# A change to a kernel

A Trainium2 kernel in Tile. Each change is traced through the code before it is run; then its result is given, and at the end why.

## The inputs

From the reference program:

~~~python
kernel_name = 'mk_flamingo_gated_d1_seqx_r4_b375f2'
~~~

The reference program's inputs, by name, type and shape:

~~~text
x: float32 [4, 512, 512]
ctx_1024: float32 [4, 512, 256]
g_xattn: float32 [1]
g_ffn: float32 [1]
L0_xattn_in_proj_w: float32 [512, 256]
L0_xattn_conv_w: float32 [512, 4]
L0_xattn_conv_b: float32 [512]
L0_xattn_x_proj_w: float32 [48, 512]
L0_xattn_dt_proj_w: float32 [512, 16]
L0_xattn_dt_proj_b: float32 [512]
L0_xattn_A_log: float32 [512, 16]
L0_xattn_D: float32 [512]
L0_ffn_W1: float32 [7, 512, 512]
L0_ffn_Wg: float32 [7, 512, 512]
L0_ffn_W2: float32 [7, 512, 512]
L0_ffn_Ws1: float32 [512, 512]
L0_ffn_Wsg: float32 [512, 512]
L0_ffn_Ws2: float32 [512, 512]
L0_ffn_gate_w: float32 [512, 7]
L0_ffn_gate_b: float32 [7]
L0_ffn_biases: float32 [7]
~~~

## The kernel

This version passes the check below. Parts that the changes do not touch are left out, as marked.

~~~python
from contextlib import ExitStack
import concourse.bass as bass
import concourse.tile as tile
from concourse import mybir
from concourse.bass import ts
from concourse.masks import make_identity
from concourse._compat import with_exitstack
F32 = mybir.dt.float32
AF = mybir.ActivationFunctionType
ALU = mybir.AluOpType
AX = mybir.AxisListType
PSUM = bass.MemoryType.PSUM
DRAM = bass.MemoryType.DRAM
P = 128
NS = 16
DR = 16
DCONV = 4
NE = 7
TOPK = 3
EPS = 1e-5
NG = 2
I32 = mybir.dt.int32
CW, CB, DTB, DD, AL = 0, 4, 5, 6, 7
NPAR = 7 + NS
NW = NE + 1
# ... lines 26 to 45 left out
):
    nc = tc.nc
    B, L, D = x.shape
    NC = D // P
    NK = ctxT.shape[1] // P
    NX = DR + 2 * NS
    CHUNKS = [(b, 0, NC) for b in range(B)]
    n_full = lambda nt: nt * TOPK + 1
    n_slot = lambda nt: (nt * P * TOPK + NE * (P - 1)) // P
    NSLOT = n_slot(NC)
    const = ctx.enter_context(tc.tile_pool(name="const", bufs=1))
    one = ctx.enter_context(tc.tile_pool(name="one", bufs=1))
    two = ctx.enter_context(tc.tile_pool(name="two", bufs=2))
    store = ctx.enter_context(tc.tile_pool(name="store", bufs=1, space=DRAM))
    wpool = ctx.enter_context(tc.tile_pool(name="weights", bufs=2))
    small = ctx.enter_context(tc.tile_pool(name="small", bufs=2))
    dram = ctx.enter_context(tc.tile_pool(name="dram", bufs=2, space=DRAM))
    ps_h = ctx.enter_context(tc.tile_pool(name="ps_h", bufs=1, space=PSUM))
    ps_o = ctx.enter_context(tc.tile_pool(name="ps_o", bufs=1, space=PSUM))
    ps_t = ctx.enter_context(tc.tile_pool(name="ps_t", bufs=2, space=PSUM))
    ps_s = ctx.enter_context(tc.tile_pool(name="ps_s", bufs=1, space=PSUM))
    ps_a = ctx.enter_context(tc.tile_pool(name="ps_a", bufs=2, space=PSUM))
    ctx.enter_context(tc.manual_schedule())
    in_w = const.tile([P, NK, D], F32, tag="in_w", name="in_w")
    nc.sync.dma_start(in_w, in_wT.rearrange("(k p) e -> p k e", p=P))
    homes = [const.tile([P, NC, L], F32, tag=f"home{k}", name=f"home{k}") for k in range(5)]
    def load_ctx(b):
        if b == 1:
            cT = homes[4][:, 0:NK, :]
        else:
            cT = one.tile([P, NK, L], F32, tag="cT", name=f"cT_{b}")
        nc.sync.dma_start(cT, ctxT[b].rearrange("(k p) l -> p k l", p=P))
        return cT
    def load_x(b):
        xx = two.tile([P, NC, D], F32, tag="xx", name=f"xx_{b}")
        nc.sync.dma_start(xx, x[b].rearrange("(c p) d -> p c d", p=P))
        return xx
    ctxs, xxs = {0: load_ctx(0)}, {}
    pr = const.tile([P, NC, NPAR], F32, tag="pr", name="pr")
    nc.sync.dma_start(pr, par)
    x_w = const.tile([P, NC, NX], F32, tag="x_w", name="x_w")
    nc.sync.dma_start(x_w, x_wT.rearrange("(c p) k -> p c k", p=P))
    dt_w = const.tile([DR, D], F32, tag="dt_w", name="dt_w")
    nc.sync.dma_start(dt_w, dt_wT)
    gs = const.tile([P, 2], F32, tag="gs", name="gs")
    nc.sync.dma_start(gs, g.to_broadcast([P, 2]))
    ctxs[1] = load_ctx(1)
    xxs[0] = load_x(0)
    gw = const.tile([P, NC, NE], F32, tag="gw", name="gw")
    nc.sync.dma_start(gw, gate_w.rearrange("(c p) e -> p c e", p=P))
    gb = const.tile([NE, 1], F32, tag="gb", name="gb")
    nc.sync.dma_start(gb, gate_bb[:, 0:NE].rearrange("o e -> e o"))
    bias = const.tile([P, NE], F32, tag="bias", name="bias")
    nc.sync.dma_start(bias, gate_bb[:, NE : 2 * NE].to_broadcast([P, NE]))
    between = const.tile([P, 1], F32, tag="between", name="between")
    mhalf = const.tile([P, NC], F32, tag="mhalf", name="mhalf")
    nc.gpsimd.memset(mhalf, -0.5)
    ident = const.tile([P, P], F32, tag="ident", name="ident")
    make_identity(nc, ident)
    tie = const.tile([P, NE, NE], F32, tag="tie", name="tie")
# ... lines 106 to 108 left out
    before = const.tile([P, P], F32, tag="before", name="before")
    nc.gpsimd.memset(before, 1.0)
    nc.gpsimd.affine_select(
        before, before, pattern=[[1, P]], compare_op=ALU.is_gt, fill=0.0, base=0, channel_multiplier=-1
    )
    every = const.tile([P, P], F32, tag="every", name="every")
    nc.gpsimd.memset(every, 1.0)
    full_at = const.tile([P, NC], F32, tag="full_at", name="full_at")
    nc.gpsimd.iota(full_at, pattern=[[P, NC]], base=0, channel_multiplier=0,
                   allow_small_or_imprecise_dtypes=True)
    slot_no = const.tile([P, NSLOT], F32, tag="slot_no", name="slot_no")
    nc.gpsimd.iota(slot_no, pattern=[[1, NSLOT]], base=0, channel_multiplier=0,
                   allow_small_or_imprecise_dtypes=True)
    choice = const.tile([P, TOPK], F32, tag="choice", name="choice")
    nc.gpsimd.iota(choice, pattern=[[1, TOPK]], base=0, channel_multiplier=0,
                   allow_small_or_imprecise_dtypes=True)
    xs = [store.tile([NSLOT * P, D + NW], F32, tag=f"xs{k}", name=f"xs{k}") for k in range(2)]
    acc = store.tile([P + B * L, D], F32, tag="acc", name="acc")
    empty = two.tile([P, D + NW], F32, tag="xt", bufs=4, name="empty")
# ... lines 128 to 130 left out
    expert_no = const.tile([P, NE], F32, tag="expert_no", name="expert_no")
    nc.gpsimd.iota(expert_no, pattern=[[1, NE]], base=0, channel_multiplier=0,
                   allow_small_or_imprecise_dtypes=True)
    def clear():
        nc.sync.dma_start(acc[0:P, :], empty[:, 0:D])
        for dst in xs:
            for i in range(0, NSLOT, 6):
                k = min(6, NSLOT - i)
                nc.sync.dma_start(
                    dst[i * P : (i + k) * P, :].rearrange("(i p) d -> p i d", p=P),
                    empty.unsqueeze(1).to_broadcast([P, k, D + NW]),
                )
                yield
    tg = const.tile([P, 2], F32, tag="tg", name="tg")
    nc.scalar.activation(tg, gs, AF.Tanh)
    a_neg = const.tile([P, NC, NS], F32, tag="a_neg", name="a_neg")
    nc.scalar.activation(a_neg, pr[:, :, AL : AL + NS], AF.Exp)
    nc.vector.tensor_scalar(a_neg, a_neg, -1.0, None, ALU.mult)
    ALL = ((ps_s, "s"), (ps_h, "p1"), (ps_t, "pt"), (ps_h, "p2"), (ps_t, "pt"), (ps_o, "po"))
    SOME = ((ps_s, "s"), (ps_t, "pt"), (ps_o, "po"), (ps_t, "pt"))
    banks = ALL
    n_spare = 0
    def spare(name):
        nonlocal n_spare
        n_spare += 1
        pool, tag = banks[n_spare % len(banks)]
        return pool.tile([P, L], F32, tag=tag, name=name)
    def stats(st, mv, xx, c):
        nc.vector.bn_stats(st[:, c, :], xx[:, c, :])
        nc.vector.bn_aggr(mv[:, c, :], st[:, c, :])
    def row_scale(mv, what):
        n = mv.shape[1]
        ve = small.tile([P, n], F32, tag="ve", name=f"ve_{what}")
        nc.vector.tensor_scalar(ve, mv[:, :, 1], EPS, None, ALU.add)
        rstd = small.tile([P, n], F32, tag=f"rstd{what[0]}", name=f"rstd_{what}")
        nc.gpsimd.tensor_tensor(rstd, ve, mhalf[:, 0:n], ALU.pow)
        return rstd
    class Layer:
        def __init__(self, b, u, delta, y):
            self.b, self.u, self.delta, self.y = b, u, delta, y
            self.pin, self.pdt, self.z, self.ln = {}, {}, {}, {}
            self.n_rest = self.n_soft = self.n_du = self.n_mul = 0
            self.bcs, self.hs = {}, {}
        def in_proj(self, c, bank=None):
            cT = ctxs[self.b]
            self.pin[c] = bank or spare(f"pin_{self.b}_{c}")
            for k in range(NK):
                nc.tensor.matmul(
                    self.pin[c], in_w[:, k, ts(c, P)], cT[:, k, :], start=(k == 0), stop=(k == NK - 1)
                )
        def conv(self, c):
            pin = self.pin.pop(c)
            xc = self.u[:, c, :]
            last = CW + DCONV - 1
            nc.scalar.activation(
                xc, pin, AF.Identity, bias=pr[:, c, CB : CB + 1], scale=pr[:, c, last : last + 1]
            )
            for k in range(1, DCONV):
                nc.vector.scalar_tensor_tensor(
                    xc[:, k:], pin[:, 0 : L - k], pr[:, c, last - k : last - k + 1], xc[:, k:],
                    ALU.mult, ALU.add,
                )
        def silu(self, c):
            nc.scalar.activation(self.u[:, c, :], self.u[:, c, :], AF.Silu)
        def x_proj(self):
            self.pxd = spare(f"pxd_{self.b}")
            for c in range(NC):
                nc.tensor.matmul(
                    self.pxd[:NX, :], x_w[:, c, :], self.u[:, c, :], start=(c == 0), stop=(c == NC - 1)
                )
        def rows_out(self):
            self.xd = one.tile([NX, L], F32, tag="xd", name=f"xd_{self.b}")
            nc.scalar.copy(self.xd, self.pxd[:NX, :])
            self.rows = dram.tile([2, NS, L], F32, tag="rows", name=f"rows_{self.b}")
            nc.scalar.dma_start(self.rows.rearrange("k n l -> (k n) l"), self.xd[DR:NX, :])
        def load_bc(self, g0):
            bc = two.tile([P, 2, NG, L], F32, tag="bc", name=f"bc_{self.b}_{g0}")
            nc.sync.dma_start(bc, self.rows[:, g0 : g0 + NG, :].partition_broadcast(P))
            self.bcs[g0] = bc
        def dt_proj(self, c):
            self.pdt[c] = spare(f"pdt_{self.b}_{c}")
            nc.tensor.matmul(self.pdt[c], dt_w[:, ts(c, P)], self.xd[0:DR, :], start=True, stop=True)
        def abs_relu(self, c, by_vector=False):
            dtb = pr[:, c, DTB : DTB + 1]
            self.z[c] = two.tile([P, L], F32, tag="z", bufs=NC, name=f"z_{self.b}_{c}")
            pdt = self.pdt.pop(c)
            nc.scalar.activation(self.delta[:, c, :], pdt, AF.Relu, bias=dtb)
            self.by_vector = by_vector
            if by_vector:
                nc.vector.scalar_tensor_tensor(
                    self.z[c], self.delta[:, c, :], 2.0, pdt, ALU.mult, ALU.subtract
                )
            else:
                nc.scalar.activation(self.z[c], pdt, AF.Abs, bias=dtb)
        def exp(self, c):
            bias = pr[:, c, DTB : DTB + 1] if self.by_vector else 0.0
            nc.scalar.activation(self.z[c], self.z[c], AF.Exp, scale=-1.0, bias=bias)
        def log(self, c, own):
            if own:
                self.ln[c] = two.tile([P, L], F32, tag="t", bufs=3, name=f"ln_{self.b}_{c}")
            else:
                self.ln[c] = self.y[:, c, :]
            nc.scalar.activation(self.ln[c], self.z[c], AF.Ln, bias=1.0)
        def rest_of_z(self, c):
            assert c == self.n_rest
            self.n_rest += 1
            z = self.z[c]
            w = two.tile([P, L], F32, tag="t", bufs=3, name=f"w_{self.b}_{c}")
            nc.vector.tensor_scalar(w, z, 1.0, None, ALU.add)
            nc.vector.scalar_tensor_tensor(z, w, 1.0, z, ALU.subtract, ALU.subtract)
        def soft(self, c):
            if self.n_rest == c:
                self.rest_of_z(c)
            assert c == self.n_soft
            self.n_soft += 1
            z, ln = self.z.pop(c), self.ln.pop(c)
            nc.vector.tensor_tensor(z, ln, z, ALU.subtract)
            nc.vector.tensor_tensor(self.delta[:, c, :], self.delta[:, c, :], z, ALU.add)
        def d_u(self, c):
            assert c == self.n_du
            self.n_du += 1
            nc.scalar.activation(self.y[:, c, :], self.u[:, c, :], AF.Copy, scale=pr[:, c, DD : DD + 1])
        def mul(self, c):
            assert c == self.n_mul
            self.n_mul += 1
            if self.n_du == c:
                self.d_u(c)
            nc.vector.tensor_tensor(self.u[:, c, :], self.u[:, c, :], self.delta[:, c, :], ALU.mult)
    layers = {0: Layer(0, homes[0], homes[1], homes[2]), 1: Layer(1, homes[3], homes[4], homes[1])}
    loop_done, shared_done = set(), set()
    later = []
    def flush():
        while later:
            later.pop(0)()
    def ahead(ly):
        for c in range(NC):
            ly.in_proj(c)
            yield 0.0
            ly.conv(c)
            later.append(lambda c=c: ly.silu(c))
            yield 2.3
        flush()
        yield 0.0
        yield from ahead_delta(ly)
        for c0 in range(0, NC, 2):
            for c in range(c0, c0 + 2):
                ly.log(c, own=True)
            yield 0.0
            for c in range(c0, c0 + 2):
                ly.soft(c)
                yield 2.5
    def ahead_delta(ly):
        ly.x_proj()
        yield 0.0
        ly.rows_out()
        yield 0.0
        for c in range(NC):
            if c > 0:
                ly.abs_relu(c - 1)
            ly.dt_proj(c)
            yield 0.0
        ly.abs_relu(NC - 1)
        for c in range(NC):
            ly.exp(c)
        yield 0.0
    def front():
# ... lines 297 to 314 left out
        l1.in_proj(2, ps_a.tile([P, L], F32, tag="da", name="pin_1_2"))
        l1.in_proj(3, ps_s.tile([P, L], F32, tag="s", name="pin_1_3"))
# ... lines 317 to 329 left out
    def norm_x(b, c=None):
        if b not in normed_x:
            st = small.tile([P, NC, 6], F32, tag="st", name=f"st_z_{b}")
            mv = small.tile([P, NC, 2], F32, tag="mvz", name=f"mv_z_{b}")
            normed_x[b] = [st, mv]
        st, mv = normed_x[b]
        for k in range(NC) if c is None else [c]:
            stats(st, mv, xxs[b], k)
        if c is None or c == NC - 1:
            normed_x[b] = mv, row_scale(mv, f"z_{b}")
    def silus_x(b):
        mv, rstd = normed_x.pop(b)
        nmr = small.tile([P, NC], F32, tag="nmr", name=f"nmr_{b}")
        nc.vector.scalar_tensor_tensor(nmr, mv[:, :, 0], -1.0, rstd, ALU.mult, ALU.mult)
        sz = one.tile([P, NC, D + NW], F32, tag="xn", name=f"sz_{b}")
        szs = [sz[:, k, 0:L] for k in range(NC)]
        def silu_x(k):
            nc.scalar.activation(
                szs[k], xxs[b][:, k, :], AF.Silu, bias=nmr[:, k : k + 1], scale=rstd[:, k : k + 1]
            )
# ... lines 350 to 352 left out
    def loop(b, sums):
        ly = layers[b]
        u, delta, y = ly.u, ly.delta, ly.y
        if b > 0 and b + 1 < B:
            layers[b + 1] = Layer(b + 1, layers[b - 1].u, layers[b - 1].y, layers[b].delta)
        nxt = layers.get(b + 1)
        todo = iter(())
        if b == 0:
            todo = ahead_delta(nxt)
        elif nxt is not None:
            todo = ahead(nxt)
        szs = None
        steps = [(g0, c) for g0 in range(0, NS, NG) for c in range(NC)]
        def gate(c):
            total = y[:, c, :] if sums is None else sums[c]
            nc.vector.tensor_tensor(y[:, c, :], total, szs[c], ALU.mult)
        def finish(n, h):
# ... lines 370 to 377 left out
            if sums is None:
                if b - 1 in shared_done:
                    cost += next(todo, 0.0)
                if nxt is not None and g0 + NG == NS and 0 < c <= nxt.n_du:
                    nxt.mul(c - 1)
                    cost += 0.7
# ... lines 384 to 396 left out
            return cost
        def ready(layer, n):
            g0, c = steps[n]
            cost = 0.0
            if g0 == 0 and layer.n_soft == c:
                layer.soft(c)
                cost += 1.4
            if g0 == 0 and layer.n_mul == c:
                layer.mul(c)
                cost += 0.7
            return cost
        def product(layer, n):
            g0, c = steps[n]
            h = two.tile([P, NG, L], F32, tag="h", name=f"h_{layer.b}_{g0}_{c}")
            nc.gpsimd.tensor_tensor(
                h, layer.bcs[g0][:, 0], layer.u[:, c, :].unsqueeze(1).to_broadcast([P, NG, L]), ALU.mult
            )
            layer.hs[n] = h
        def decay(n, j):
            g0, c = steps[n]
            da = ps_a.tile([P, L], F32, tag="da", name=f"da_{b}_{g0}_{c}_{j}")
            nc.scalar.activation(da, delta[:, c, :], AF.Exp, scale=a_neg[:, c, g0 + j : g0 + j + 1])
            return da
        last = len(steps) - 1
        h_before = None
        for n, (g0, c) in enumerate(steps):
# ... lines 423 to 425 left out
            if n not in ly.hs:
                cost += ready(ly, n)
                product(ly, n)
            das = []
            if b == 0:
                das = [decay(n, j) for j in range(NG)]
            if n < last:
                cost += ready(ly, n + 1)
            if sums is not None and g0 == 0:
                nc.tensor.matmul(sums[c], ident, y[:, c, :], start=True, stop=False)
            h = ly.hs.pop(n)
            for j in range(NG):
                da = das[j] if das else decay(n, j)
                nc.vector.tensor_tensor_scan(h[:, j, :], da, h[:, j, :], 0.0, ALU.mult, ALU.add)
            if n < last:
                product(ly, n + 1)
            elif nxt is not None and nxt.n_mul > 0:
                product(nxt, 0)
            if b == 0 and g0 == 0:
                if c == 0:
# ... lines 446 to 470 left out
        cost = finish(last, h_before)
        gate(NC - 1)
        if b == 0:
            cost += ready(nxt, 0)
            product(nxt, 0)
        loop_done.add(b)
        for d in todo:
            cost += d
        yield cost + (2.0 if sums is not None else 2.7)
    def ssm(sums):
        for b in range(B):
            yield from loop(b, sums if b == 0 else None)
    held, routed = {}, {}
    def post(q):
        b, t0, nt = CHUNKS[q]
        y, xx = layers[b].y, xxs[b]
        st = small.tile([P, nt, 6], F32, tag="st", name=f"st_f_{q}")
        mv = small.tile([P, nt, 2], F32, tag="mvf", name=f"mv_f_{q}")
        for t in range(nt):
            pt = spare(f"pt_{q}_{t}")
            for c in range(NC):
                nc.tensor.transpose(pt[:, ts(c, P)], y[:, c, ts(t0 + t, P)], ident)
            x_t = xx[:, t0 + t, :]
            nc.vector.scalar_tensor_tensor(x_t, pt, tg[:, 0:1], x_t, ALU.mult, ALU.add)
            nc.vector.bn_stats(st[:, t, :], x_t)
            nc.vector.bn_aggr(mv[:, t, :], st[:, t, :])
            yield 1.7, 1.7
        rstd = row_scale(mv, f"f_{q}")
        xnT = layers[b].u[:, :, 0 : nt * P]
        xns = one.tile([P, NC, D + NW], F32, tag="xn", name=f"xn_{q}")
        yield 1.5, 1.5, True
        for t in range(nt):
            xn = xns[:, t, 0:D]
            nc.vector.tensor_scalar(
                xn, xx[:, t0 + t, :], mv[:, t, 0:1], rstd[:, t : t + 1], ALU.subtract, ALU.mult
            )
            pn = spare(f"pn_{q}_{t}").rearrange("p (c q) -> p c q", c=NC)
            for c in range(NC):
                nc.tensor.transpose(pn[:, c, :], xn[:, ts(c, P)], ident)
            nc.scalar.copy(xnT[:, :, ts(t, P)], pn)
            yield 1.0, 1.0
        nc.gpsimd.iota(
            xns[:, 0:nt, D + NE], pattern=[[P, nt]], base=P + b * L + t0 * P, channel_multiplier=1,
            allow_small_or_imprecise_dtypes=True,
        )
        normed[q] = xnT, xns
    normed = {}
    def route(q):
        _, _, nt = CHUNKS[q]
        M, slots = nt * P, n_slot(nt)
        xnT, xns = normed.pop(q)
# ... lines 522 to 524 left out
        lg = two.tile([P, L], F32, tag="t", bufs=3, name=f"lg_{q}")
# ... lines 526 to 531 left out
        def tile_(name, shape):
            return small.tile([P, *shape], F32, tag=name, name=f"{name}_{q}")
        def over_t(ap):
            return ap.unsqueeze(1).to_broadcast([P, nt, NE])
        def over_e(ap):
            return ap.unsqueeze(2).to_broadcast([P, nt, NE])
# ... lines 538 to 540 left out
        nc.vector.tensor_tensor(pb, pg, over_e(s), ALU.subtract)
        nc.scalar.activation(pb, pb, AF.Exp)
        s2 = tile_("s2", [nt])
        nc.vector.tensor_reduce(s2, pb, AX.X, ALU.add)
        nc.vector.reciprocal(s2, s2)
        nc.vector.tensor_tensor(pb, pb, over_e(s2), ALU.mult)
# ... lines 547 to 552 left out
        be = bp.unsqueeze(3).to_broadcast(full)
# ... lines 554 to 592 left out
        tiles = tile_("tiles", [NE])
# ... lines 594 to 597 left out
        pos = tile_("pos", [nt, NE])
# ... lines 599 to 606 left out
        place = small.tile([P, nt, TOPK], I32, tag="place", name=f"place_{q}")
# ... lines 608 to 617 left out
        table = small.tile([P, slots + 1], I32, tag="table", name=f"table_{q}")
# ... lines 619 to 630 left out
    class Weights:
        def __init__(self, what, src):
            self.what, self.src, self.t = what, src, {}
        def load(self, k, into=None):
            t = into or wpool.tile([P, NC, D], F32, tag=f"w{k}", name=f"w{k}_{self.what}")
            nc.sync.dma_start(t, self.src(k))
            self.t[k] = t
    def shared_weights(q):
        return Weights(f"s{q}", lambda k: (ws1, wsg, ws2)[k].rearrange("(c p) h -> p c h", p=P))
    def tile_weights(q, i, table):
        e = nc.values_load(
            table[0:1, i : i + 1], engines=[mybir.EngineType.SP], min_val=0, max_val=NE - 1,
            skip_runtime_bounds_check_because="a count of comparisons, cut off at NE - 1",
        )
        return Weights(
            f"{q}_{i}", lambda k: (w1, wg, w2)[k][bass.ds(e, 1)].rearrange("o (c p) h -> p (o c) h", p=P)
        )
    def turn(src, what):
        pt = ps_t.tile([P, NC, P], F32, tag="pt", name=f"pt_{what}")
        for c in range(NC):
            nc.tensor.transpose(pt[:, c, :], src[:, ts(c, P)], ident)
        return pt
    def turned(pt, what):
        t = two.tile([P, NC, P], F32, tag="turned", bufs=3, name=f"turned_{what}")
        nc.scalar.copy(t, pt)
        return t
    def mm(pool, tag, name, lhs, rhs, n=D):
        p = pool.tile([P, D], F32, tag=tag, name=name)
        for c in range(NC):
            nc.tensor.matmul(p[:, 0:n], lhs(c), rhs(c), start=(c == 0), stop=(c == NC - 1))
        return p
    def rows_in(q, i):
        xt = two.tile([P, D + NW], F32, tag="xt", bufs=4, name=f"xt_{q}_{i}")[:, 0:D]
        nc.sync.dma_start(xt, xs[q % 2][ts(i, P), 0:D])
        return xt
    def slot_rows(q, expert):
        b, _, nt = CHUNKS[q]
        slots = n_slot(nt)
        ex = small.tile([P, slots, NW], F32, tag="ex", name=f"ex_{q}")
        nc.sync.dma_start(ex, xs[q % 2][0 : slots * P, D : D + NW].rearrange("(i p) c -> p i c", p=P))
        yield
        of = small.tile([P, slots, NE], F32, tag="of", name=f"of_{q}")
        nc.vector.tensor_tensor(
            of,
            expert.unsqueeze(2).to_broadcast([P, slots, NE]),
            expert_no.unsqueeze(1).to_broadcast([P, slots, NE]),
            ALU.is_equal,
        )
        nc.vector.tensor_tensor(of, of, ex[:, :, 0:NE], ALU.mult)
        weight = small.tile([P, slots], F32, tag="weight", name=f"weight_{q}")
        nc.vector.tensor_reduce(weight, of, AX.X, ALU.add)
        nc.vector.scalar_tensor_tensor(weight, ex[:, :, NE], P + b * L - 0.5, weight, ALU.is_gt, ALU.mult)
        row = small.tile([P, slots], I32, tag="row", name=f"row_{q}")
        nc.vector.tensor_copy(row, ex[:, :, NE])
        yield weight, row
    def out_scaled(q, i, po):
        yo = two.tile([P, D], F32, tag="yo", bufs=3, name=f"yo_{q}_{i}")
        nc.scalar.activation(yo, po, AF.Copy, scale=slot_of[q][0][:, i : i + 1])
        return yo
    def add_rows(q, i, yo):
        nc.gpsimd.indirect_dma_start(
            acc, bass.IndirectOffsetOnAxis(ap=slot_of[q][1][:, i : i + 1], axis=0), yo, None,
            compute_op=ALU.add,
        )
    def rows_done(b):
        for t in range(NC):
            nc.sync.dma_start(out[b, ts(t, P), :], acc[P + b * L + t * P : P + b * L + (t + 1) * P, :])
    slot_of = {}
    def rest(q, i, table, n, into):
        with tc.If(n > i):
            what = f"{q}_{i}"
            w = tile_weights(q, i, table)
            for k in range(3):
                w.load(k, into[k])
            xT = turned(turn(rows_in(q, i), f"x_{what}"), f"x_{what}")
            p1 = mm(ps_h, "p1", f"p1_{what}", lambda c: xT[:, c, :], lambda c: w.t[0][:, c, :])
            p2 = mm(ps_h, "p2", f"p2_{what}", lambda c: xT[:, c, :], lambda c: w.t[1][:, c, :])
            h = two.tile([P, D], F32, tag="sg", name=f"h_{what}")
            nc.scalar.activation(h, p1, AF.Silu)
            nc.vector.tensor_tensor(h, h, p2, ALU.mult)
            hT = turned(turn(h, f"h_{what}"), f"h_{what}")
            po = mm(ps_o, "po", f"po_{what}", lambda c: hT[:, c, :], lambda c: w.t[2][:, c, :])
            add_rows(q, i, out_scaled(q, i, po))
            if i + 1 < n_slot(CHUNKS[q][2]):
                rest(q, i + 1, table, n, into)
    SLOT = 3.5
    def experts(q):
        nonlocal banks
        b, t0, nt = CHUNKS[q]
        M, last_tile = nt * P, n_full(nt) - 1
        slots = n_slot(nt)
        part = SLOT * nt / NC
        xx = xxs[b]
        xnT, _ = normed[q]
        ws = held.pop(q)
        W = {-1: ws}
        hTs = layers[b].y[:, :, 0:M]
        xt, xT, hs, hT = {}, {}, {}, {}
        way = route(q)
        def sgs(hc, p1):
            sg = two.tile([P, L], F32, tag="sg", name=f"sgs_{q}_{hc}")
            nc.scalar.activation(sg[:, 0:M], p1[:, 0:M], AF.Silu)
            return sg
        def half(k, hc):
            pool, tag = (((ps_h, "p1"), (ps_o, "po")), ((ps_h, "p2"), (ps_t, "pt")))[k][hc % 2]
            return mm(
                pool, tag, f"p{k + 1}s_{q}_{hc}", lambda c: ws.t[k][:, c, ts(hc, P)], lambda c: xnT[:, c, :], M
            )
        def hidden(hc):
            p2, sg = p2s.pop(hc), sg_s.pop(hc)
            nc.vector.tensor_tensor(hTs[:, hc, :], sg[:, 0:M], p2[:, 0:M], ALU.mult)
        p2s, sg_s = {}, {}
        next(way)
        banks = SOME[:1]
        yield part, 0.0
        for hc in range(NC):
            if hc == 0:
                next(way)
            elif hc > 1:
                next(way, None)
            p1 = half(0, hc)
            if hc == 1:
                next(way)
# ... lines 754 to 757 left out
            yield part, (4.1 if hc == 1 else 0), hc in (1, 2)
            if hc > 0:
                hidden(hc - 1)
            sg_s[hc] = sgs(hc, p1)
            p2s[hc] = half(1, hc)
            next(way, None)
            yield part, (5.5 if hc == 0 else 0.7), hc == 1
        for _ in way:
            pass
        W[1] = tile_weights(q, 1, table)
        W[1].load(0)
        def add_shared(t):
            x_t = xx[:, t0 + t, :]
            nc.vector.scalar_tensor_tensor(x_t, pos.pop(t), tg[:, 1:2], x_t, ALU.mult, ALU.add)
            first = P + b * L + (t0 + t) * P
            nc.sync.dma_start(acc[first : first + P, :], x_t)
        def second(t, cs):
            if t not in pos:
                pool, tag = ((ps_h, "p1"), (ps_o, "po"), (ps_h, "p2"), (ps_t, "pt"))[t]
                pos[t] = pool.tile([P, D], F32, tag=tag, name=f"pos_{q}_{t}")
            for c in cs:
                nc.tensor.matmul(
                    pos[t], hTs[:, c, ts(t, P)], ws.t[2][:, c, :], start=(c == 0), stop=(c == NC - 1)
                )
        pos = {}
        second(0, range(NC - 1))
        second(1, range(1))
        hidden(NC - 1)
        W[1].load(1)
        yield SLOT, 0.7
        second(1, range(1, NC - 1))
        second(0, [NC - 1])
        second(1, [NC - 1])
        for i in range(4):
            xt[i] = rows_in(q, i)
        yield SLOT, 0.0
        for t in range(2, nt):
            second(t, range(NC))
            add_shared(t - 2)
            yield SLOT, 0.75
        W[1].load(2)
        pt = turn(xt.pop(0), f"x_{q}_0")
        for t in range(nt - 2, nt):
            add_shared(t)
        shared_done.add(b)
        pth, po, yos = {}, {}, {}
        rows_of_slots = slot_rows(q, expert)
        xT[0] = turned(pt, f"x_{q}_0")
        for i in range(last_tile + 2):
            real = i <= last_tile
            if real:
                what = f"{q}_{i}"
                p1 = mm(ps_h, "p1", f"p1_{what}", lambda c: xT[i][:, c, :], lambda c: W[i].t[0][:, c, :])
            if i - 2 in po:
                yos[i - 2] = out_scaled(q, i - 2, po.pop(i - 2))
            if i == 0:
                next(rows_of_slots)
                if b > 0:
                    rows_done(b - 1)
            if real and i + 1 <= last_tile and i >= 1:
                W[i + 1].load(1)
            if i == last_tile:
# ... lines 820 to 823 left out
            if real:
                yield SLOT, 0.0
            if i - 2 in yos:
                add_rows(q, i - 2, yos.pop(i - 2))
            if i == 1:
                slot_of[q] = next(rows_of_slots)
                if b + 2 < B:
                    xxs[b + 2] = load_x(b + 2)
            if real:
                h = two.tile([P, D], F32, tag="sg", name=f"h_{what}")
                nc.scalar.activation(h, p1, AF.Silu)
                flush()
                hs[i] = h
                if 2 <= i + 1 <= last_tile:
                    W[i + 1].load(2)
                if 4 <= i + 3 <= last_tile:
                    xt[i + 3] = rows_in(q, i + 3)
            if i - 1 in hs:
                pth[i - 1] = turn(hs.pop(i - 1), f"h_{q}_{i - 1}")
            if real:
                p2 = mm(ps_h, "p2", f"p2_{what}", lambda c: xT[i][:, c, :], lambda c: W[i].t[1][:, c, :])
                yield SLOT + 0.6, 0.0
            if i - 1 in pth:
                hT[i - 1] = turned(pth.pop(i - 1), f"h_{q}_{i - 1}")
            if real:
                nc.vector.tensor_tensor(hs[i], hs[i], p2, ALU.mult)
                if i + 2 <= last_tile:
                    W[i + 2] = tile_weights(q, i + 2, table)
                    W[i + 2].load(0)
            if i + 1 <= last_tile:
                pt = turn(xt.pop(i + 1), f"x_{q}_{i + 1}")
                xT[i + 1] = turned(pt, f"x_{q}_{i + 1}")
            if i - 1 in hT:
                po[i - 1] = mm(
                    ps_o, "po", f"po_{q}_{i - 1}", lambda c: hT[i - 1][:, c, :], lambda c: W[i - 1].t[2][:, c, :]
                )
            yield SLOT + 0.6, 0.7
            if i == last_tile:
                into = [
                    wpool.tile([P, NC, D], F32, tag=f"w{k}", name=f"w{k}_r{q}") for k in range(3)
                ]
            if i == last_tile and q + 1 < len(CHUNKS):
                held[q + 1] = shared_weights(q + 1)
                for k in range(2):
                    held[q + 1].load(k)
        i = last_tile
        add_rows(q, i, out_scaled(q, i, po.pop(i)))
# ... lines 871 to 875 left out
    def moe():
        nonlocal banks
        for q, (b, _, _) in enumerate(CHUNKS):
            while b not in loop_done:
                yield None
            banks = ALL
            yield from post(q)
            banks = SOME
            yield from experts(q)
    def first_loads():
        for k in range(3):
            held[0].load(k)
            yield
        yield from clear()
        xxs[1] = load_x(1)
        yield
    held[-1] = wpool.tile([P, 2, NG, L], F32, tag="w0", name="hc")
    front()
    held[0] = shared_weights(0)
    early = first_loads()
    sums = [
        pool.tile([P, L], F32, tag=tag, name=f"sum_{c}")
        for c, (pool, tag) in enumerate(((ps_h, "p1"), (ps_h, "p2"), (ps_o, "po"), (ps_t, "pt")))
    ]
    banks = SOME[:1]
    steps = ssm(sums)
    tV = tP = 0.0
    for slot in moe():
# ... lines 904 to 909 left out
        must = len(slot) > 2 and slot[2]
# ... lines 911 to 916 left out
def kernel(**inputs):
# ... lines 918 to 946 left out
    for name, v in ins:
        v = _np.ascontiguousarray(v)
        arrays[f"in_{name}_dram"] = v
        args.append(
            nc.dram_tensor(f"in_{name}_dram", v.shape, _mybir.dt.from_np(v.dtype), kind="ExternalInput").ap()
        )
    args.append(nc.dram_tensor("out_0_dram", a["x"].shape, _mybir.dt.float32, kind="ExternalOutput").ap())
# ... lines 954 to 958 left out
~~~

## The check

Each version is built for the chip and then run in the instruction-level simulator with its race detector on. The run must end, and the outputs must be finite and agree with the reference within bounds. A version can fail by a data race, a semaphore race, a deadlock, NaN or inf, wrong values, a read of memory that it has not written, or a refusal by the build. The simulator fills memory that was never written with NaN and refuses most reads of bytes that still belong to an earlier tile. Tile gives a tile its slot at its first write; tiles of one tag take their slots in the order in which the code first writes them, while other ready work may be reordered; a deadlock over slots is found when the kernel is built. The race detector takes semaphore waits and drains, with what follows from them, as order. Queue order serves between TensorE's matmuls and transposes, except in the row-tile case below; on another engine it does not order a compute instruction's write after an earlier compute instruction's read, whatever the distance. It also counts as data races, when nothing orders them, two engines on one PSUM bank and 32-partition quadrant, reads included; two matmuls from different row tiles of one tiling mode into one bank and quadrant; and two Pool instructions in which different Q7 cores both read or both write the same 16 partitions, the cores being counted from each operand's start partition. A wait on an engine's compute instruction covers its earlier compute instructions. Most reads of SBUF or PSUM bytes last written under another tensor's name are refused, padding included.

## Change 1, to the kernel above

~~~diff
--- before.py
+++ after.py
@@ -170,7 +170,7 @@
             self.b, self.u, self.delta, self.y = b, u, delta, y
             self.pin, self.pdt, self.z, self.ln = {}, {}, {}, {}
             self.n_rest = self.n_soft = self.n_du = self.n_mul = 0
-            self.bcs, self.hs = {}, {}
+            self.bcs, self.hs, self.das = {}, {}, {}
         def in_proj(self, c, bank=None):
             cT = ctxs[self.b]
             self.pin[c] = bank or spare(f"pin_{self.b}_{c}")
@@ -352,7 +352,7 @@
         return szs
     def loop(b, sums):
         ly = layers[b]
-        u, delta, y = ly.u, ly.delta, ly.y
+        y = ly.y
         if b > 0 and b + 1 < B:
             layers[b + 1] = Layer(b + 1, layers[b - 1].u, layers[b - 1].y, layers[b].delta)
         nxt = layers.get(b + 1)
@@ -361,6 +361,7 @@
             todo = ahead_delta(nxt)
         elif nxt is not None:
             todo = ahead(nxt)
+        n_todo, done = 2 * NC + 1 + (NC + 3) + 3 * (NC // 2), [0]
         szs = None
         steps = [(g0, c) for g0 in range(0, NS, NG) for c in range(NC)]
         def gate(c):
@@ -377,7 +378,10 @@
             nc.vector.tensor_tensor(hc, h, bc[:, 1], ALU.mult)
             if sums is None:
                 if b - 1 in shared_done:
-                    cost += next(todo, 0.0)
+                    left = max(n_todo - done[0], 0)
+                    for _ in range(max(1, -(-left // max(1, len(steps) - NC - n)))):
+                        done[0] += 1
+                        cost += next(todo, 0.0)
                 if nxt is not None and g0 + NG == NS and 0 < c <= nxt.n_du:
                     nxt.mul(c - 1)
                     cost += 0.7
@@ -412,11 +416,13 @@
                 h, layer.bcs[g0][:, 0], layer.u[:, c, :].unsqueeze(1).to_broadcast([P, NG, L]), ALU.mult
             )
             layer.hs[n] = h
-        def decay(n, j):
+        def decay(layer, n):
             g0, c = steps[n]
-            da = ps_a.tile([P, L], F32, tag="da", name=f"da_{b}_{g0}_{c}_{j}")
-            nc.scalar.activation(da, delta[:, c, :], AF.Exp, scale=a_neg[:, c, g0 + j : g0 + j + 1])
-            return da
+            layer.das[n] = []
+            for k in range(g0, g0 + NG):
+                da = ps_a.tile([P, L], F32, tag="da", name=f"da_{layer.b}_{k}_{c}")
+                nc.scalar.activation(da, layer.delta[:, c, :], AF.Exp, scale=a_neg[:, c, k : k + 1])
+                layer.das[n].append(da)
         last = len(steps) - 1
         h_before = None
         for n, (g0, c) in enumerate(steps):
@@ -426,21 +432,21 @@
             if n not in ly.hs:
                 cost += ready(ly, n)
                 product(ly, n)
-            das = []
-            if b == 0:
-                das = [decay(n, j) for j in range(NG)]
+            if n not in ly.das:
+                decay(ly, n)
             if n < last:
                 cost += ready(ly, n + 1)
             if sums is not None and g0 == 0:
                 nc.tensor.matmul(sums[c], ident, y[:, c, :], start=True, stop=False)
             h = ly.hs.pop(n)
-            for j in range(NG):
-                da = das[j] if das else decay(n, j)
+            for j, da in enumerate(ly.das.pop(n)):
                 nc.vector.tensor_tensor_scan(h[:, j, :], da, h[:, j, :], 0.0, ALU.mult, ALU.add)
             if n < last:
                 product(ly, n + 1)
+                decay(ly, n + 1)
             elif nxt is not None and nxt.n_mul > 0:
                 product(nxt, 0)
+                decay(nxt, 0)
             if b == 0 and g0 == 0:
                 if c == 0:
                     nxt.conv(NC - 1)
@@ -473,6 +479,7 @@
         if b == 0:
             cost += ready(nxt, 0)
             product(nxt, 0)
+            decay(nxt, 0)
         loop_done.add(b)
         for d in todo:
             cost += d
@@ -486,33 +493,57 @@
         y, xx = layers[b].y, xxs[b]
         st = small.tile([P, nt, 6], F32, tag="st", name=f"st_f_{q}")
         mv = small.tile([P, nt, 2], F32, tag="mvf", name=f"mv_f_{q}")
-        for t in range(nt):
-            pt = spare(f"pt_{q}_{t}")
+        pts, pns = {}, {}
+        xnT = layers[b].u[:, :, 0 : nt * P]
+        def turn_y(t):
+            pts[t] = spare(f"pt_{q}_{t}")
             for c in range(NC):
-                nc.tensor.transpose(pt[:, ts(c, P)], y[:, c, ts(t0 + t, P)], ident)
+                nc.tensor.transpose(pts[t][:, ts(c, P)], y[:, c, ts(t0 + t, P)], ident)
+        def add_y(t):
             x_t = xx[:, t0 + t, :]
-            nc.vector.scalar_tensor_tensor(x_t, pt, tg[:, 0:1], x_t, ALU.mult, ALU.add)
+            nc.vector.scalar_tensor_tensor(x_t, pts.pop(t), tg[:, 0:1], x_t, ALU.mult, ALU.add)
             nc.vector.bn_stats(st[:, t, :], x_t)
             nc.vector.bn_aggr(mv[:, t, :], st[:, t, :])
-            yield 1.7, 1.7
+        def norm(t):
+            nc.vector.tensor_scalar(
+                xns[:, t, 0:D], xx[:, t0 + t, :], mv[:, t, 0:1], rstd[:, t : t + 1],
+                ALU.subtract, ALU.mult,
+            )
+        def turn_xn(t):
+            pns[t] = spare(f"pn_{q}_{t}").rearrange("p (c q) -> p c q", c=NC)
+            for c in range(NC):
+                nc.tensor.transpose(pns[t][:, c, :], xns[:, t, ts(c, P)], ident)
+        def copy_xn(t):
+            nc.scalar.copy(xnT[:, :, ts(t, P)], pns.pop(t))
+        pairs = [range(t, min(t + 2, nt)) for t in range(0, nt, 2)]
+        def each(f, ts_):
+            for t in ts_:
+                f(t)
+        each(turn_y, pairs[0])
+        yield 1.6, 0.0
+        for k, pair in enumerate(pairs):
+            each(add_y, pair)
+            if k + 1 < len(pairs):
+                each(turn_y, pairs[k + 1])
+                yield 1.6, 3.2
         rstd = row_scale(mv, f"f_{q}")
-        xnT = layers[b].u[:, :, 0 : nt * P]
         xns = one.tile([P, NC, D + NW], F32, tag="xn", name=f"xn_{q}")
-        yield 1.5, 1.5, True
-        for t in range(nt):
-            xn = xns[:, t, 0:D]
-            nc.vector.tensor_scalar(
-                xn, xx[:, t0 + t, :], mv[:, t, 0:1], rstd[:, t : t + 1], ALU.subtract, ALU.mult
-            )
-            pn = spare(f"pn_{q}_{t}").rearrange("p (c q) -> p c q", c=NC)
-            for c in range(NC):
-                nc.tensor.transpose(pn[:, c, :], xn[:, ts(c, P)], ident)
-            nc.scalar.copy(xnT[:, :, ts(t, P)], pn)
-            yield 1.0, 1.0
         nc.gpsimd.iota(
             xns[:, 0:nt, D + NE], pattern=[[P, nt]], base=P + b * L + t0 * P, channel_multiplier=1,
             allow_small_or_imprecise_dtypes=True,
         )
+        yield 0.0, 3.4, True
+        each(norm, pairs[0])
+        yield 0.0, 1.4
+        for k, pair in enumerate(pairs):
+            if k > 0:
+                each(copy_xn, pairs[k - 1])
+            else:
+                for more in pairs[1:]:
+                    each(norm, more)
+            each(turn_xn, pair)
+            yield 1.8, (1.4 if k == 0 else 0.0)
+        each(copy_xn, pairs[-1])
         normed[q] = xnT, xns
     normed = {}
     def route(q):
@@ -540,6 +571,7 @@
         pb = tile_("pb", [nt, NE])
         nc.vector.tensor_tensor(pb, pg, over_e(s), ALU.subtract)
         nc.scalar.activation(pb, pb, AF.Exp)
+        yield
         s2 = tile_("s2", [nt])
         nc.vector.tensor_reduce(s2, pb, AX.X, ALU.add)
         nc.vector.reciprocal(s2, s2)
@@ -713,7 +745,7 @@
             add_rows(q, i, out_scaled(q, i, po))
             if i + 1 < n_slot(CHUNKS[q][2]):
                 rest(q, i + 1, table, n, into)
-    SLOT = 3.5
+    SLOT = 3.75
     def experts(q):
         nonlocal banks
         b, t0, nt = CHUNKS[q]
@@ -723,54 +755,44 @@
         xx = xxs[b]
         xnT, _ = normed[q]
         ws = held.pop(q)
-        W = {-1: ws}
+        W = {}
         hTs = layers[b].y[:, :, 0:M]
         xt, xT, hs, hT = {}, {}, {}, {}
         way = route(q)
-        def sgs(hc, p1):
-            sg = two.tile([P, L], F32, tag="sg", name=f"sgs_{q}_{hc}")
-            nc.scalar.activation(sg[:, 0:M], p1[:, 0:M], AF.Silu)
-            return sg
+        p1s, p2s, sg_s, pos = {}, {}, {}, {}
         def half(k, hc):
             pool, tag = (((ps_h, "p1"), (ps_o, "po")), ((ps_h, "p2"), (ps_t, "pt")))[k][hc % 2]
-            return mm(
+            (p1s, p2s)[k][hc] = mm(
                 pool, tag, f"p{k + 1}s_{q}_{hc}", lambda c: ws.t[k][:, c, ts(hc, P)], lambda c: xnT[:, c, :], M
             )
+        def sgs(hc):
+            sg_s[hc] = two.tile([P, L], F32, tag="sg", name=f"sgs_{q}_{hc}")
+            nc.scalar.activation(sg_s[hc][:, 0:M], p1s.pop(hc)[:, 0:M], AF.Silu)
         def hidden(hc):
-            p2, sg = p2s.pop(hc), sg_s.pop(hc)
-            nc.vector.tensor_tensor(hTs[:, hc, :], sg[:, 0:M], p2[:, 0:M], ALU.mult)
-        p2s, sg_s = {}, {}
+            nc.vector.tensor_tensor(hTs[:, hc, :], sg_s.pop(hc)[:, 0:M], p2s.pop(hc)[:, 0:M], ALU.mult)
         next(way)
         banks = SOME[:1]
         yield part, 0.0
         for hc in range(NC):
-            if hc == 0:
-                next(way)
-            elif hc > 1:
-                next(way, None)
-            p1 = half(0, hc)
+            if hc > 0:
+                sgs(hc - 1)
+            next(way, None)
+            half(0, hc)
+            yield part, (2.8 if hc == 1 else 0.0), hc == 1
+            if hc > 0:
+                hidden(hc - 1)
+            next(way, None)
             if hc == 1:
-                next(way)
                 expert, table = routed.pop(q)
                 W[0] = tile_weights(q, 0, table)
                 for k in range(3):
                     W[0].load(k)
-            yield part, (4.1 if hc == 1 else 0), hc in (1, 2)
-            if hc > 0:
-                hidden(hc - 1)
-            sg_s[hc] = sgs(hc, p1)
-            p2s[hc] = half(1, hc)
-            next(way, None)
-            yield part, (5.5 if hc == 0 else 0.7), hc == 1
+            half(1, hc)
+            yield part, (0.4, 4.8, 0.7, 0.7)[hc], hc < 3
         for _ in way:
             pass
         W[1] = tile_weights(q, 1, table)
         W[1].load(0)
-        def add_shared(t):
-            x_t = xx[:, t0 + t, :]
-            nc.vector.scalar_tensor_tensor(x_t, pos.pop(t), tg[:, 1:2], x_t, ALU.mult, ALU.add)
-            first = P + b * L + (t0 + t) * P
-            nc.sync.dma_start(acc[first : first + P, :], x_t)
         def second(t, cs):
             if t not in pos:
                 pool, tag = ((ps_h, "p1"), (ps_o, "po"), (ps_h, "p2"), (ps_t, "pt"))[t]
@@ -779,95 +801,118 @@
                 nc.tensor.matmul(
                     pos[t], hTs[:, c, ts(t, P)], ws.t[2][:, c, :], start=(c == 0), stop=(c == NC - 1)
                 )
-        pos = {}
+        def add_shared(t):
+            x_t = xx[:, t0 + t, :]
+            nc.vector.scalar_tensor_tensor(x_t, pos.pop(t), tg[:, 1:2], x_t, ALU.mult, ALU.add)
+            first = P + b * L + (t0 + t) * P
+            nc.sync.dma_start(acc[first : first + P, :], x_t)
+        sgs(NC - 1)
         second(0, range(NC - 1))
         second(1, range(1))
+        yield SLOT, 0.0
         hidden(NC - 1)
         W[1].load(1)
+        second(1, range(1, NC - 1))
+        second(2, range(2))
         yield SLOT, 0.7
-        second(1, range(1, NC - 1))
-        second(0, [NC - 1])
-        second(1, [NC - 1])
         for i in range(4):
             xt[i] = rows_in(q, i)
+        second(2, range(2, NC - 1))
+        for t in range(3):
+            second(t, [NC - 1])
         yield SLOT, 0.0
-        for t in range(2, nt):
-            second(t, range(NC))
-            add_shared(t - 2)
-            yield SLOT, 0.75
+        add_shared(0)
+        second(3, range(NC))
+        pt = turn(xt.pop(0), f"x_{q}_0")
+        yield SLOT, 0.75
+        add_shared(1)
+        add_shared(2)
         W[1].load(2)
-        pt = turn(xt.pop(0), f"x_{q}_0")
-        for t in range(nt - 2, nt):
-            add_shared(t)
-        shared_done.add(b)
-        pth, po, yos = {}, {}, {}
+        xT[0] = turned(pt, f"x_{q}_0")
+        p1, p2, ptx, pth, po, yos = {}, {}, {}, {}, {}, {}
         rows_of_slots = slot_rows(q, expert)
-        xT[0] = turned(pt, f"x_{q}_0")
-        for i in range(last_tile + 2):
-            real = i <= last_tile
-            if real:
-                what = f"{q}_{i}"
-                p1 = mm(ps_h, "p1", f"p1_{what}", lambda c: xT[i][:, c, :], lambda c: W[i].t[0][:, c, :])
-            if i - 2 in po:
-                yos[i - 2] = out_scaled(q, i - 2, po.pop(i - 2))
+        def gated(i):
+            nc.vector.tensor_tensor(hs[i], hs[i], p2.pop(i), ALU.mult)
+        def turn_h(i):
+            pth[i] = turn(hs.pop(i), f"h_{q}_{i}")
+        def copy_h(i):
+            hT[i] = turned(pth.pop(i), f"h_{q}_{i}")
+        def output(i):
+            po[i] = mm(ps_o, "po", f"po_{q}_{i}", lambda c: hT[i][:, c, :], lambda c: W[i].t[2][:, c, :])
+        def out(i):
+            yos[i] = out_scaled(q, i, po.pop(i))
+        for i in range(last_tile + 1):
+            what = f"{q}_{i}"
+            if i > 0:
+                gated(i - 1)
+            if i > 1:
+                copy_h(i - 2)
+            p1[i] = mm(ps_h, "p1", f"p1_{what}", lambda c: xT[i][:, c, :], lambda c: W[i].t[0][:, c, :])
             if i == 0:
+                add_shared(3)
+                shared_done.add(b)
                 next(rows_of_slots)
                 if b > 0:
                     rows_done(b - 1)
-            if real and i + 1 <= last_tile and i >= 1:
+            if i == 1:
+                slot_of[q] = next(rows_of_slots)
+                if b + 2 < B:
+                    xxs[b + 2] = load_x(b + 2)
+            if i > 0 and i + 1 <= last_tile:
                 W[i + 1].load(1)
+            if i > 2:
+                W[i - 1].load(2)
             if i == last_tile:
                 n = nc.values_load(
                     table[0:1, slots : slots + 1], min_val=0, max_val=slots,
                     skip_runtime_bounds_check_because="no more tiles than slots can be in use",
                 )
-            if real:
-                yield SLOT, 0.0
-            if i - 2 in yos:
-                add_rows(q, i - 2, yos.pop(i - 2))
-            if i == 1:
-                slot_of[q] = next(rows_of_slots)
-                if b + 2 < B:
-                    xxs[b + 2] = load_x(b + 2)
-            if real:
-                h = two.tile([P, D], F32, tag="sg", name=f"h_{what}")
-                nc.scalar.activation(h, p1, AF.Silu)
-                flush()
-                hs[i] = h
-                if 2 <= i + 1 <= last_tile:
-                    W[i + 1].load(2)
-                if 4 <= i + 3 <= last_tile:
-                    xt[i + 3] = rows_in(q, i + 3)
-            if i - 1 in hs:
-                pth[i - 1] = turn(hs.pop(i - 1), f"h_{q}_{i - 1}")
-            if real:
-                p2 = mm(ps_h, "p2", f"p2_{what}", lambda c: xT[i][:, c, :], lambda c: W[i].t[1][:, c, :])
-                yield SLOT + 0.6, 0.0
-            if i - 1 in pth:
-                hT[i - 1] = turned(pth.pop(i - 1), f"h_{q}_{i - 1}")
-            if real:
-                nc.vector.tensor_tensor(hs[i], hs[i], p2, ALU.mult)
-                if i + 2 <= last_tile:
-                    W[i + 2] = tile_weights(q, i + 2, table)
-                    W[i + 2].load(0)
-            if i + 1 <= last_tile:
-                pt = turn(xt.pop(i + 1), f"x_{q}_{i + 1}")
-                xT[i + 1] = turned(pt, f"x_{q}_{i + 1}")
-            if i - 1 in hT:
-                po[i - 1] = mm(
-                    ps_o, "po", f"po_{q}_{i - 1}", lambda c: hT[i - 1][:, c, :], lambda c: W[i - 1].t[2][:, c, :]
-                )
-            yield SLOT + 0.6, 0.7
+            yield SLOT, 0.7
+            if i > 2:
+                out(i - 3)
+            if i < last_tile:
+                ptx[i + 1] = turn(xt.pop(i + 1), f"x_{q}_{i + 1}")
+            p2[i] = mm(ps_h, "p2", f"p2_{what}", lambda c: xT[i][:, c, :], lambda c: W[i].t[1][:, c, :])
+            if 4 <= i + 3 <= last_tile:
+                xt[i + 3] = rows_in(q, i + 3)
+            yield SLOT + 0.6, 0.0
+            if i < last_tile:
+                xT[i + 1] = turned(ptx.pop(i + 1), f"x_{q}_{i + 1}")
+            hs[i] = two.tile([P, D], F32, tag="sg", name=f"h_{what}")
+            nc.scalar.activation(hs[i], p1.pop(i), AF.Silu)
+            flush()
+            if i > 0:
+                turn_h(i - 1)
+            if i + 2 <= last_tile:
+                W[i + 2] = tile_weights(q, i + 2, table)
+                W[i + 2].load(0)
+            if i > 1:
+                output(i - 2)
+            if i > 2:
+                add_rows(q, i - 3, yos.pop(i - 3))
             if i == last_tile:
-                into = [
-                    wpool.tile([P, NC, D], F32, tag=f"w{k}", name=f"w{k}_r{q}") for k in range(3)
-                ]
-            if i == last_tile and q + 1 < len(CHUNKS):
-                held[q + 1] = shared_weights(q + 1)
-                for k in range(2):
-                    held[q + 1].load(k)
+                W[i].load(2)
+                into = [wpool.tile([P, NC, D], F32, tag=f"w{k}", name=f"w{k}_r{q}") for k in range(3)]
+                if q + 1 < len(CHUNKS):
+                    held[q + 1] = shared_weights(q + 1)
+                    for k in range(2):
+                        held[q + 1].load(k)
+            yield SLOT + 0.6, 0.0
         i = last_tile
-        add_rows(q, i, out_scaled(q, i, po.pop(i)))
+        gated(i)
+        out(i - 2)
+        copy_h(i - 1)
+        output(i - 1)
+        turn_h(i)
+        yield SLOT + 0.6, 0.7
+        add_rows(q, i - 2, yos.pop(i - 2))
+        copy_h(i)
+        out(i - 1)
+        output(i)
+        yield SLOT, 0.0
+        add_rows(q, i - 1, yos.pop(i - 1))
+        out(i)
+        add_rows(q, i, yos.pop(i))
         if q + 1 < len(CHUNKS):
             held[q + 1].load(2)
         rest(q, last_tile + 1, table, n, into)
@@ -875,13 +920,21 @@
             rows_done(b)
     def moe():
         nonlocal banks
+        posts = [post(q) for q in range(len(CHUNKS))]
         for q, (b, _, _) in enumerate(CHUNKS):
             while b not in loop_done:
                 yield None
             banks = ALL
-            yield from post(q)
+            yield from posts[q]
             banks = SOME
-            yield from experts(q)
+            for slot in experts(q):
+                yield slot
+                if q + 1 < len(CHUNKS) and CHUNKS[q + 1][0] in loop_done:
+                    others, banks = banks, SOME[:2]
+                    piece = next(posts[q + 1], None)
+                    banks = others
+                    if piece is not None:
+                        yield piece
     def first_loads():
         for k in range(3):
             held[0].load(k)
~~~

### Trace

1. Hunks in order.
- `Layer` gains `das`. `loop` drops its `u`, `delta` aliases and paces `todo` with `n_todo`.
- `decay(layer, n)` fills two `da` banks (ps_a, bufs=2) one step ahead, and across loops.
- `post` works in pairs of `spare` banks, with `xns` (tag `xn`, bufs=1). `route` gains one yield.
- `experts` is re-staged over p1, p2, po, pt, `turned`, `sg`, `yo`, w0 to w2 and xt.
- `moe` runs pieces of `posts[q + 1]` inside `experts(q)` on `SOME[:2]`, that is s and pt.

2. Todo count. `ahead` yields 8 times for in_proj and conv, once after `flush()`, NC+3 = 7 times in `ahead_delta`, and 3 times for each of two pairs. The sum is 22. `n_todo` = 9+7+6 = 22. The steps number 8*4 = 32, so the divisor is 28-n, floored at 1. An exhausted iterator gives 0.0. The pacing ends before the last group, where `nxt.mul(c - 1)` is used.

3. Decay. At step 0 the loop makes das[0]. Both scans are written, then `decay(ly, 1)` takes the two banks they release. `ready(ly, n + 1)` stands earlier, so `soft` has finished that delta chunk. The same holds at n = 15. At n = 31 with b > 0, `nxt.n_mul > 0` means chunk 0 of nxt's delta is final. For b = 0, `ready(nxt, 0)` precedes `decay(nxt, 0)`. Could the early decay read overwritten data? Layer b+1's y is layer b's delta, written by `d_u`. Decays only move earlier, ahead of that write, and the dependency is recorded in code order. Two da tiles cross into the next loop, where `ly.das.pop(0)` consumes them. `pin_1_2` also uses tag da; its release lies in left-out lines, but the old loop 0 already needed two da tiles at n = 0.

4. Route count. Before, the calls ahead of `routed.pop(q)` were 1 initial, 2 in hc=0 and 1 in hc=1, making 4. Now they are 1+2+2 = 5, and one yield was added. The count closes, although route's other yields are partly left out.

5. Shared expert banks. p1: half(0,2) follows `sgs(0)`. po: half(0,3) follows `sgs(1)`. p2: half(1,2) follows `hidden(0)`. pt: half(1,3) follows `hidden(1)`. Then second(0) takes p1 after `sgs(2)`, second(1) takes po after `sgs(NC - 1)`, second(2) takes p2 after `hidden(2)`, and second(3) takes pt. Each `pos[t]` gets c = 0..3 once, start on 0 and stop on 3. The open groups lie in different banks, so no start flag clears another's bits (the Trainium skill's PSUM page). The read of hTs chunk 3 follows `hidden(NC - 1)`.

6. Expert loop, last_tile = 12.
- i=0: p1[0] follows `add_shared(0)`; ptx[1] follows `add_shared(3)`; p2[0] follows `add_shared(2)`.
- i=2: gated(1) frees p2, and copy_h(0) frees pt. Then come p1[2], ptx[3], p2[2], turn_h(1) and output(0).
- i=7: out(4) frees po before output(5). Silu of p1[7] frees p1 for i=8.
- i=12: output(10); the tail then does out(10), output(11), out(11), output(12), out(12). po alternates with its reader each time. hs[i] reuses the slot of hs[i-2], turned one trip earlier.

7. `turned`, bufs=3, runs x0, x1, x2, h0, x3, h1, x4. h0 reuses x0 and x3 reuses x1, both finished. In the middle, h(i-2) replaces x(i-1), and x(i+1) replaces h(i-3), used by output(i-3) one trip before. At the end h11 replaces h9 and h12 replaces x12, whose p2[12] is issued. No cycle.

8. Weights, bufs=2. W[1].load(0), (1), (2) follow the last half(0), half(1) and second(3). W[2].load(2) at i=3 needs output(0), from i=2. W[11].load(2) at i=12 needs output(9), from i=11. W[12].load(2) follows output(10). held[q+1].load(2) follows output(12) and needs output(11). Each output(k) follows W[k].load(2): output(1) at i=3 uses W[1], loaded early; output(2) at i=4 uses the i=3 load. `into` is first written in `rest`, after held's loads.

9. xt, yo and acc. xt[4] at i=1 replaces xt[0], already turned. yo, bufs=3, is written in one stage and drained in the next. `add_shared(3)` is written before the first `add_rows`, so Tile's dependency on `acc` orders the accumulate after the plain write. xxs[b+2] loads at i=1, after that last read of xx.

10. Does `post` in isolation hold? `turn_y` of a pair uses two spares; `add_y` of that pair precedes the next `turn_y`. `xns` gets iota on column D+NE and norm on 0:D. All four norms precede the matching `turn_xn`. The last `copy_xn` runs when the generator ends, and `normed[q]` is set there. The names `xns` and `rstd` are bound before `norm` is called.

11. Interleaved post, bank s. A pending pts tile in s could block another spare user. `ahead` of loop q+2 is gated by `b - 1 in shared_done`, that is q+1, which has not yet happened, apart from the final drain of `todo`. The other possible user is route(q), which is early in `experts(q)`. It would conflict only if loop q+1 were already done then, and the pace is set in left-out lines. With two SLOTs or more per tile and 13 tiles, loop q+1 plausibly ends in the tile loop.

12. Bank pt. Across each yield in the tile loop the experts hold one pt tile (pth or ptx) and post holds at most one. That makes two of two. Near `turn(xt.pop(0), ...)` the experts hold two, pos[3] and x0. A pending post tile would make PE wait on `add_y` or `copy_xn`, written in the next piece. Vector and Scalar reach those without needing the blocked transpose, so that is a wait and not a cycle.

13. Tag `xn`, bufs=1. xns_{q+1} is now written inside `experts(q)`. Its predecessors are sz_{q+1}, finished by `gate(NC - 1)` before `loop_done.add(b)`, and xns_q, finished by route(q)'s scatter. The successor sz_{q+2} must follow route(q+1). The old code needed that order too, since its xns_{q+1} came later still. `SLOT = 3.75` gives the scans slightly more time per slot, so the loops could run ahead. The deciding pacing lines (904-916) and silus_x's call site are left out.

14. Aliasing. post(q+1) writes layers[q+1].u and reads its y. Layer q+3 reuses both, only after `shared_done` for q+1, which now follows second(3). The pair u, delta of layer q+2 are other homes. `xx` of q+1 is altered in place after loop q+1 is done with its silu.

15. Weighing. No certain fault stands in the printed lines. The riskiest new access is the early post with its s, pt and xn tiles. It is closed by the guard `CHUNKS[q + 1][0] in loop_done` and by `SOME[:2]`, with a residual slot deadlock if the unseen pacing lets a loop run too far ahead. The forecast is a pass, with deadlock as the leading alternative.

Verdict before the run: it passes the check (chance of passing: 73 in 100).

### Result

The version deadlocked.

~~~text
DeadlockException: Deadlock detected!
Tile pt_x_0_13_2243 (needed by I-2234, BassTileConditionalBlock from kernel.py::732) is waiting for a slot of tag 'pt' of pool 'ps_t' (bufs=2); only 1 of that tag's slots is held (by pt_1_2_2214), but this control-flow block can't start until as many are free as its body uses.
If the tiles on a line above must be live at the same time, raise bufs= for their tag or give some of them another tag.
  line 1007, in kernel: with _tile.TileContext(nc) as tc:
~~~

## Trying a fix

`pt_x_0_13` belongs to the `tc.If` that `rest(0, 13)` opens. The block wants both `pt` slots free, and `pt_1_2` holds one. That tile is the early `post(1)`'s: `turn_y(2)` fills it from `SOME[:2]`, and its only reader, `add_y(2)`, is written one piece later. `moe` ran the piece with `turn_y(2)` after the last slot yielded by `experts(0)`; on resuming, `experts(0)` writes the block. So the block waits for a read written behind it. The `next(posts[q + 1], None)` in `moe` set it off. Step 12 counts `pt` tiles in the tile loop, not at the block. A repair must have every early bank read before `rest`, unless the block or the early post gets another tag for its `pt` tiles. Pieces that end in `turn_xn` carry the same slip, so both `pts` and `pns` must be empty there.

~~~diff
--- before.py
+++ after.py
@@ -489,4 +489,5 @@
             yield from loop(b, sums if b == 0 else None)
     held, routed = {}, {}
+    unread = {}
     def post(q):
         b, t0, nt = CHUNKS[q]
@@ -494,5 +495,5 @@
         st = small.tile([P, nt, 6], F32, tag="st", name=f"st_f_{q}")
         mv = small.tile([P, nt, 2], F32, tag="mvf", name=f"mv_f_{q}")
-        pts, pns = {}, {}
+        pts, pns = unread[q] = {}, {}
         xnT = layers[b].u[:, :, 0 : nt * P]
         def turn_y(t):
@@ -916,10 +917,15 @@
         if q + 1 < len(CHUNKS):
             held[q + 1].load(2)
+        if any(unread.get(q + 1, ())):
+            others, banks = banks, SOME[:2]
+            while any(unread[q + 1]):
+                next(posts[q + 1], None)
+            banks = others
         rest(q, last_tile + 1, table, n, into)
         if q + 1 == len(CHUNKS):
             rows_done(b)
+    posts = [post(q) for q in range(len(CHUNKS))]
     def moe():
         nonlocal banks
-        posts = [post(q) for q in range(len(CHUNKS))]
         for q, (b, _, _) in enumerate(CHUNKS):
             while b not in loop_done:
~~~

Before the block, at most two more pieces of the next post are written. They stop with `pts` and `pns` both empty, so neither `pt` nor `s` is held, and the experts have read all their own `pt` tiles. Each continued pair reads the old two banks before it fills two. The remaining risks are a later chunk that meets a left-out user of `s` or tag `xn` while the early post holds it, and another fault hidden by this deadlock. A pass is more likely than not. Chance of passing: 74 in 100.

The patched version passed the check.

The run confirms that reading the early post's banks before `rest` removes the deadlock; the patched version was not run on a chip. The patch cures the fault. "A repair must have every early bank read" is too wide: the block uses no `s`, so of the early banks only the `pt` tile stood in its way. It drops the yields of up to two pieces. The `turn_xn` case was not tested alone.

## Why change 1 failed

Tile schedules a `tc.If` as one unit, and the message adds that it starts only with as many slots free as its body uses. Under this kernel's `tc.manual_schedule()` the block also keeps its place in the written order, so an instruction written after it on an engine that the block uses cannot free a slot for it. Before the change `moe` ran each `post` whole, by `yield from post(q)`, before `experts(q)`, so no transpose of a post was still unread when `rest` was written.

On a chip. The build stops while the instructions are being ordered, so no program exists and nothing reaches a chip.

The trace in hindsight. Step 12 went wrong. It counted `pt` slots inside the tile loop and near `turn(xt.pop(0), ...)`, where it called a pending post tile "a wait and not a cycle", and stopped there. The last place where `experts(q)` takes `pt` is `rest(q, last_tile + 1, table, n, into)`, which no step examined for `pt`; step 8 names `rest` only for weights. The check was to list what `post` holds across each yield (a pair after `turn_y` or `turn_xn`) and set it against the code after the tail's last yield, `yield SLOT, 0.0`.

Step 12's count inside the tile loop holds as an upper bound: the tile of `turn_h(i - 1)` and `ptx` are each held across a single, different yield, and across `yield SLOT, 0.7` the experts hold none. Step 11's guess that loop q+1 ends in the tile loop missed for q = 0: `turn_y(2)` stands in the second piece of `post(1)`, and that piece was the last before the block, so the first piece followed the tail's first yield and loop 1 ended in that slot. The pacing that decides this is in left-out lines, but the message names the tile. Step 15 named a slot deadlock, but through pacing that runs a loop too far ahead. It took the guard and `SOME[:2]` to close the early post. The guard only says when a piece may start, and `SOME[:2]` includes `pt`.

To carry over. When a generator that keeps a pool tile across a yield is newly interleaved with code that contains a `tc.If` block, check every tag the block's body uses against the tiles then held: under `tc.manual_schedule()`, a reader written after the block on an engine that the block uses cannot free them.
